# A change to a kernel

A Trainium2 kernel in raw Bass. Each change is traced through the code before it is run; then its result is given, and at the end why.

## The inputs

The reference program's inputs, by name, type and shape:

~~~text
x: float32 [3125, 128]
src: int32 [100000]
dst: int32 [100000]
edge_weight: float32 [100000]
L0_gnn_W1: float32 [3, 128, 128]
L0_gnn_b1: float32 [3, 128]
L0_gnn_W2: float32 [3, 128, 128]
L0_gnn_b2: float32 [3, 128]
L0_gnn_gamma: float32 [3, 128]
L0_gnn_beta: float32 [3, 128]
L1_gnn_W_in: float32 [128, 32]
L1_gnn_b_in: float32 [32]
L1_gnn_Wl0: float32 [32, 128]
L1_gnn_bl0: float32 [128]
L1_gnn_Wr0: float32 [32, 128]
L1_gnn_br0: float32 [128]
L1_gnn_att0: float32 [4, 32]
L1_gnn_bo0: float32 [128]
L1_gnn_g0: float32 [128]
L1_gnn_be0: float32 [128]
L1_gnn_Wl1: float32 [128, 128]
L1_gnn_bl1: float32 [128]
L1_gnn_Wr1: float32 [128, 128]
L1_gnn_br1: float32 [128]
L1_gnn_att1: float32 [4, 32]
L1_gnn_bo1: float32 [128]
L1_gnn_g1: float32 [128]
L1_gnn_be1: float32 [128]
L1_gnn_Wl2: float32 [128, 128]
L1_gnn_bl2: float32 [128]
L1_gnn_Wr2: float32 [128, 128]
L1_gnn_br2: float32 [128]
L1_gnn_att2: float32 [4, 32]
L1_gnn_bo2: float32 [128]
L1_gnn_g2: float32 [128]
L1_gnn_be2: float32 [128]
L1_gnn_W_out: float32 [128, 128]
L1_gnn_b_out: float32 [128]
L2_gnn_hyperedge_weight: float32 [625]
L2_gnn_W: float32 [128, 128]
L2_gnn_b: float32 [128]
L3_gnn_mW1: float32 [257, 128]
L3_gnn_mb1: float32 [128]
L3_gnn_mW2: float32 [128, 128]
L3_gnn_mb2: float32 [128]
L3_gnn_uW1: float32 [256, 128]
L3_gnn_ub1: float32 [128]
L3_gnn_ln_g: float32 [128]
L3_gnn_ln_b: float32 [128]
L3_gnn_uW2: float32 [128, 128]
L3_gnn_ub2: float32 [128]
~~~

## The kernel

This version passes the check below. Parts that the changes do not touch are left out, as marked.

~~~python
from contextlib import ExitStack
from itertools import count
import concourse.bass as bass
from concourse import mybir
F32 = mybir.dt.float32
BF16 = mybir.dt.bfloat16
F16 = mybir.dt.float16
I32 = mybir.dt.int32
ALU = mybir.AluOpType
ACT = mybir.ActivationFunctionType
AX_X = mybir.AxisListType.X
N = 3125
E = 100000
D = 128
HYPER = 625
HEADS, HID = 4, 32
P = 125
WIN = N // P
TILES = E // P
# ... lines 20 to 22 left out
QUADS = TILES // HALF
RING = 20
STAGES = RING // HALF
HELD = 18
TEAMS = QUADS + WIN - 1
BLOCKS = 14
BSTEPS = TEAMS // BLOCKS
BT = BSTEPS * HALF
SIDE_BLOCKS = BLOCKS // 2
GROUP = BSTEPS // 4
# ... lines 33 to 35 left out
STEPS = TEAMS * HALF
PAIR = 2 * HALF
LOOPS = TEAMS // 2
AHEAD = 4
PAD = STEPS + AHEAD * HALF
ACCW = D + 2 * HEADS + 1
ROW = D + HEADS
# ... lines 43 to 61 left out
SIDE = 2 * CHUNK
FIELDS = 6
COLS = FIELDS * SIDE
UNIT = 16
FIVE = 5
LANES = 128
GIVING = 9
GIVERS = GIVING * HALF
EXTRA = LANES - P
SHARE = GIVING + 1
ALONE = P - EXTRA * GIVERS
# ... lines 73 to 77 left out
class Link:
    def __init__(self, eng, sem):
        self.eng, self.sem, self.n = eng, sem, 0
    def __call__(self, ins):
        ins.then_inc(self.sem, 1)
        self.n += 1
        self.eng.wait_ge(self.sem, self.n)
def each(ap, n):
# ... lines 86 to 92 left out
class Scope:
    stages = count()
    def __init__(self, nc):
        self.nc, self.ctx, self.stage, self.used = nc, ExitStack(), next(Scope.stages), []
# ... lines 97 to 99 left out
    def __exit__(self, *a):
        self.ctx.close()
        if self.used:
            rest = list(self.nc.free_semaphores)
# ... lines 104 to 106 left out
    def sb(self, name, shape, dt=F32):
        return self.ctx.enter_context(self.nc.sbuf_tensor(f"{name}_{self.stage}", shape, dt))
    def ps(self, name, shape, dt=F32):
        return self.ctx.enter_context(self.nc.psum_tensor(f"{name}_{self.stage}", shape, dt))
    def sem(self, name):
        self.used.append(self.nc.alloc_semaphore(f"{name}_{self.stage}"))
# ... lines 113 to 118 left out
def wide(eng, dst, src, sem):
    for lo, hi in PIECES:
        eng.dma_start(dst[lo:hi], src[lo:hi]).then_inc(sem, 16)
def load(nc, pairs):
    with Scope(nc) as sc:
# ... lines 124 to 126 left out
        def _(sp):
            for dst, src in pairs:
                sp.dma_start(dst, src, allow_slow_non_contiguous=dst.shape[0] * dst.shape[-1] < 1000).then_inc(loaded, 16)
            sp.wait_ge(loaded, 16 * len(pairs))
def fetch_all(sp, pairs, sem):
    for dst, src in pairs:
        sp.dma_start(dst, src, allow_slow_non_contiguous=dst.shape[0] * dst.shape[-1] < 1000).then_inc(sem, 16)
    if pairs:
        sp.wait_ge(sem, 16 * len(pairs))
# ... lines 136 to 145 left out
        bank = sc.ps("bank", [128, GROUPS, 512])
# ... lines 147 to 161 left out
        bank = sc.ps("bank", [128, GROUPS, 512])
# ... lines 163 to 176 left out
def linear_nodes(nc, terms, bias, dst, onto=False):
    with Scope(nc) as sc:
        bank = sc.ps("bank", [128, GROUPS, 512])
# ... lines 180 to 190 left out
        def _(dve):
            for g in range(GROUPS):
                n = len(windows(g))
                dve.wait_ge(summed, g + 1)
                got = bank[0:P, g, 0:n * D].rearrange("p (w f) -> p w f", f=D)
# ... lines 196 to 204 left out
        bank = sc.ps("bank", [128, GROUPS, 512])
# ... lines 206 to 232 left out
        link(dve.scalar_tensor_tensor(out=half, in0=half, scalar=0.25, in1=half, op0=ALU.mult, op1=ALU.mult))
# ... lines 234 to 237 left out
        link(dve.scalar_tensor_tensor(out=self.off[:, :], in0=self.mean[:, :], scalar=-1.0, in1=self.rstd[:, :], op0=ALU.mult, op1=ALU.mult))
# ... lines 239 to 245 left out
def normalize(nc, y, eps, before=None, store=None, loads=()):
# ... lines 247 to 285 left out
        bank = sc.ps("bank", [128, GROUPS, 512])
# ... lines 287 to 336 left out
def prime(eng, *pairs):
    for pair in pairs:
        for sem in pair:
            eng.sem_inc(sem, 1)
def before(i, unit=1):
# ... lines 342 to 346 left out
def hold(eng, sem, value, held_up):
    eng.wait_ge(sem, value)
    eng.sem_inc(held_up, 1)
# ... lines 350 to 361 left out
def windows_of(nc, eng, g, k, n=AHEAD):
    return nc.values_load_multi_w_load_instructions(g.team_win[0:1, bass.ds(k + 1, n)], engines=(eng.engine,), min_val=0, max_val=WIN - 1,
                                                    skip_runtime_bounds_check_because="prepare counts them up from 0, one for each later window")[1]
# ... lines 365 to 367 left out
def add_sums(dve, g, i, p, sums, width, summed, added):
# ... lines 369 to 371 left out
    row = g.acc[:, bass.ds(w, 1), 0:width]
    dve.tensor_tensor(row, row, sums[:, p:p + 1, 0:width], ALU.add).then_inc(added[p], 1)
# ... lines 374 to 383 left out
def neighbour_sums(nc, g, table, y):
    width = D + 1
    with Scope(nc) as sc:
# ... lines 387 to 391 left out
        sums = sc.ps("sums", [P, 2, 512])
# ... lines 393 to 429 left out
def begin(eng, *sems):
    for sem in sems:
        eng.sem_inc(sem, AHEAD)
def after(k, lag=0):
# ... lines 434 to 456 left out
def pass_wide(nc, sp, g, table, rows, now, lone, lone_in, staged, rows_in, given, here, kept, step_done, held_up):
    early = ALONE // 2 + 1
    assert HELD >= GIVING + SHARE - 1 and RING - HELD <= GIVING - 6
    def stage(n, group):
        sp.dma_start(now[:, n, :], g.tile_src[:, bass.ds(HALF * HALF * group, HALF * HALF)]).then_inc(staged[n], 16)
    def free(quad):
        last = sp.value_load(g.quad_done[0:1, bass.ds(quad, 1)], min_val=1 + AHEAD, max_val=TEAMS + AHEAD)
        sp.wait_ge(step_done, last)
# ... lines 465 to 469 left out
    def fetch_alone(share, q, lo, hi):
        _, at = nc.values_load_multi_w_load_instructions(lone[0:1, bass.ds(ALONE * share + lo, hi - lo)], engines=(sp.engine,), min_val=0, max_val=N - 1,
                                                         skip_runtime_bounds_check_because="sources are nodes")
# ... lines 473 to 493 left out
    sp.sem_inc(kept, RING)
    for n in range(STAGES):
        stage(n, n)
    first = (SHARE * HALF - 1) * P + EXTRA * GIVERS
    sp.dma_start(lone.rearrange("p (h k) -> p h k", k=ALONE), g.src.rearrange("(a h l) -> a h l", a=1, l=SHARE * HALF * P)[:, :, first:first + ALONE]).then_inc(lone_in, 16)
    sp.wait_ge(lone_in, 16)
    quads(0)
    with sp.Fori(1, QUADS // RING) as i:
        quads(i)
    for n in range(STAGES):
        sp.wait_ge(staged[n], landed(QUADS // RING))
def pass_quads(sp, g, now, staged, rows_in, here, kept, step_done, held, picks=(), lead=0, fetch=None, fetched=None, fetching=None):
    def stage(n, group):
        sp.dma_start(now[:, n, :], g.tile_src[0:P, bass.ds(HALF * HALF * group, HALF * HALF)]).then_inc(staged[n], 16)
    def free(quad):
        last = sp.value_load(g.quad_done[0:1, bass.ds(quad, 1)], min_val=1 + AHEAD, max_val=TEAMS + AHEAD)
        sp.wait_ge(step_done, last)
        sp.sem_inc(kept, 1)
    def quads(i):
        for q in range(RING):
            if q >= held or not isinstance(i, int):
                free(RING * i + q - held)
# ... lines 516 to 523 left out
            if q % HALF == HALF - 1:
                stage(q // HALF, STAGES * i + STAGES + q // HALF)
    sp.sem_inc(kept, RING)
    for n in range(STAGES):
        stage(n, n)
    quads(0)
    with sp.Fori(1, QUADS // RING) as i:
        quads(i)
    for n in range(STAGES):
        sp.wait_ge(staged[n], landed(QUADS // RING))
def step_quads(nc, eng, g, k):
    def four(t, most):
        return nc.values_load_multi_w_load_instructions(t[0:1, bass.ds(k, AHEAD)], engines=(eng.engine,), min_val=0, max_val=most,
# ... lines 537 to 547 stand in the diff
    slots = [nc.s_assert_within(v, 0, RING - 1, skip_runtime_bounds_check_because="prepare takes it modulo the ring") for v in got[0::2]]
    return list(zip(slots, got[1::2]))
class Steps:
    def __init__(self, eng, sem, base=0):
        self.eng, self.sem, self.base, self.n = eng, sem, base, 0
# ... lines 553 to 555 left out
    def join(self):
        self.eng.wait_ge(self.sem, self.base + self.n)
# ... lines 558 to 560 left out
def attention(nc, g, table, xl, xr, ft, own_att, own_logit):
    SOFT = 37
    with Scope(nc) as sc:
        rows = sc.sb("rows", [LANES, RING, HALF, ROW])
        now = sc.sb("now", [LANES, STAGES, HALF * HALF], I32)
        lone = sc.sb("lone", [1, QUADS // SHARE * ALONE], I32)
# ... lines 567 to 571 left out
        places = (BT * HEADS, 2 * HALF * HEADS, 2 * HALF * ACCW)
        ends_at = [sum(places[:n + 1]) for n in range(len(places))]
        assert ends_at[-1] <= 2 * PAD
        logit, bent, values = (g.both.bitcast(F32)[:, e - n:e] for n, e in zip(places, ends_at))
# ... lines 576 to 592 left out
        slot = sc.sb("slot", [1, P])
        fade = sc.sb("fade", [P, HEADS])
        warmed = sc.sb("warmed", [P, 1])
        zp = sc.ps("zp", [P, 2, HALF, 256])
        sums = sc.ps("sums", [P, 2, 512])
        turn = sc.ps("turn", [128, 2, 512])
        assert max(HEADS * BT, 2 * BT + 2 * HEADS) <= 256 and 256 + D <= 512
        factor = turn[0:P, 1, 256:256 + D]
        turned_weights = turn[0:P, 0, 0:HEADS * BT].rearrange("p (h s) -> p s h", h=HEADS)
        held_up_too = sc.sem("held_up_too")
        names = ("held_up", "warm", "own_ready", "step", "soft", "here", "kept", "spread", "added", "reduced", "scaled", "summed")
        held_up, warm, own_ready, step, soft, here, kept, spread, added, reduced, scaled, summed = (sc.sem(x) for x in names)
        names = ("made", "tailed", "weighted", "closed", "accd", "turned", "ends_ready", "ends_turned", "carry_ready", "carry_turned", "shifted", "exped", "weights_turned", "faded")
        made, tailed, weighted, closed, accd, turned, ends_ready, ends_turned, carry_ready, carry_turned, shifted, exped, weights_turned, faded = (sc.sem(x) for x in names)
        rows_in = [sc.sem(f"rows_in{q}") for q in range(RING)]
        lone_in, fetching = sc.sem("lone_in"), sc.sem("fetching")
        given = [sc.sem(f"given{n}") for n in range(RING // SHARE)]
# ... lines 610 to 619 left out
        def _(act):
# ... lines 621 to 633 left out
            def weigh(b):
                act.wait_ge(shifted, b + 1)
                act.activation(weight[:, :, :], weight[:, :, :], ACT.Exp).then_inc(exped, 1)
                act.wait_ge(weights_turned, b + 1)
                act.activation(fade[:, :], sums[:, 0, 256:256 + HEADS], ACT.Exp).then_inc(faded, 1)
                act.wait_ge(soft, SOFT * b + SOFT)
# ... lines 640 to 659 left out
            last = TEAMS - BSTEPS
# ... lines 661 to 672 left out
        def _(pe):
# ... lines 674 to 692 left out
            def softmax(b, more=True):
                hold(pe, summed, after(BSTEPS * b + BSTEPS - 1), held_up_too)
                for h in range(HEADS):
                    ins = pe.transpose(turn[0:BT, 0, h * P:(h + 1) * P], logit[:, :, h], g.ident[0:P, 0:P])
                ins.then_inc(turned, 1)
                hold(pe, ends_ready, b + 1, held_up_too)
                for k in range(2):
                    ins = pe.transpose(turn[0:HEADS, 1, k * BT:(k + 1) * BT], ends[:, k, :], g.ident[0:BT, 0:BT])
                ins.then_inc(ends_turned, 1)
                hold(pe, carry_ready, b + 1, held_up_too)
                for k in range(2):
                    ins = pe.transpose(turn[0:BT, 1, 2 * BT + k * HEADS:2 * BT + (k + 1) * HEADS], carry_t[:, k, :], g.ident[0:HEADS, 0:HEADS])
                ins.then_inc(carry_turned, 1)
                ws = windows_of(nc, pe, g, BSTEPS * b + BSTEPS + 1) if more else None
                hold(pe, exped, b + 1, held_up_too)
                for n, t in enumerate((weight, mx)):
                    for h in range(HEADS):
                        pe.transpose(turn[0:P, n, h * BT:(h + 1) * BT], t[:, h, :], g.ident[0:BT, 0:BT])
                pe.matmul(sums[:, 0, 256:256 + HEADS], slot[:, :], delta[:, :], start=True, stop=True).then_inc(weights_turned, 1)
                return ws
            def four_steps(b, i, ws=None):
                for q in range(AHEAD):
                    k = BSTEPS * b + AHEAD * i + q
                    if q or not (isinstance(i, int) and i == 0):
                        sum_rows(k - BSTEPS - 1, (q - 1) % AHEAD)
                    if ws is None:
                        ws = windows_of(nc, pe, g, k + 1)
                    spread_rows(k + 1, GROUP * b + i + (q + 1) // AHEAD, (q + 1) % AHEAD, ws[q])
            pe.wait_ge(own_ready, 1)
            spread_rows(0, 0, 0, windows_of(nc, pe, g, 0, 2)[0])
            with pe.Fori(0, GROUP) as i:
# ... lines 724 to 726 left out
            with pe.Fori(1, BLOCKS) as b:
                four_steps(b, 0, softmax(b - 1))
                with pe.Fori(1, GROUP) as i:
                    four_steps(b, i)
                sum_rows(BSTEPS * b - 1, AHEAD - 1)
            softmax(BLOCKS - 1, more=False)
            with pe.Fori(0, GROUP) as i:
                for q in range(AHEAD):
                    sum_rows(TEAMS - BSTEPS + AHEAD * i + q, q)
        @block.vector
        def _(dve):
            begin(dve, added, scaled, reduced, summed, weighted, accd)
            link = Link(dve, step)
            link(dve.tensor_copy(factor, own_att))
            for w in range(0, WIN, FIVE):
                left = xl[:, w:w + FIVE, :]
                for part in range(3):
                    link(dve.tensor_copy(parts[:, part, w:w + FIVE, :], left))
                    if part < 2:
                        link(dve.tensor_tensor(rest[:, :, :], left, parts[:, part, w:w + FIVE, :], ALU.subtract))
                    left = rest[:, :, :]
            dve.sem_inc(own_ready, 1)
            for w in range(0, WIN, FIVE):
                five = slice(w, w + FIVE)
                link(dve.tensor_tensor(rest[:, :, :], xl[:, five, :], xr[:, five, :], ALU.add))
                link(dve.scalar_tensor_tensor(out=rest[:, :, 0:D], in0=rest[:, :, 0:D], scalar=0.0, in1=rows_of(factor, FIVE), op0=ALU.max, op1=ALU.mult))
                link(dve.tensor_reduce(own_logit[:, five, :], rest[:, :, 0:D].rearrange("p w (h c) -> p w h c", h=HEADS), AX_X, ALU.add))
                link(dve.tensor_tensor(own_logit[:, five, :], own_logit[:, five, :], rest[:, :, D:ROW], ALU.add))
            link(dve.memset(g.acc[:, :, :], 0.0))
            link(dve.memset(state[:, :], -BIG))
# ... lines 757 to 763 stand in the diff
                dve.tensor_tensor(z[:, p, :, :], zp[:, p, :, 0:ROW], rows[0:P, bass.ds(at, 1), :, :].rearrange("p a j f -> p (a j) f"), ALU.add).then_inc(added, 1)
                yield
                dve.wait_ge(added, after(k))
                dve.scalar_tensor_tensor(out=z[:, p, :, 0:D], in0=z[:, p, :, 0:D], scalar=0.0, in1=rows_of(factor, HALF), op0=ALU.max, op1=ALU.mult).then_inc(scaled, 1)
                yield
                dve.wait_ge(scaled, after(k))
                dve.tensor_reduce(bent[:, p, :, :], z[:, p, :, 0:D].rearrange("p j (h c) -> p j h c", h=HEADS), AX_X, ALU.add).then_inc(reduced, 1)
                yield
                dve.wait_ge(reduced, after(k))
                dve.tensor_tensor(logit[:, s, :], bent[:, p, :, :], z[:, p, :, D:ROW], ALU.add).then_inc(summed, 1)
            def weigh(c, i, q, at):
                dve.wait_ge(closed, after(c, 2))
                dve.tensor_tensor(values[:, q % 2, :, 0:D].rearrange("p j (h c) -> p j h c", h=HEADS),
                                  rows[0:P, bass.ds(at, 1), :, 0:D].rearrange("p a j (h c) -> p (a j) h c", h=HEADS),
                                  turned_weights[:, bass.ds(HALF * AHEAD * i + HALF * q, HALF), :].unsqueeze(3).broadcast_to([P, HALF, HEADS, HID]), ALU.mult).then_inc(weighted, 1)
            def add_team(c, q, w):
                dve.wait_ge(closed, after(c))
# ... lines 781 to 787 stand in the diff
                s(dve.tensor_copy(brk[:, :], breaks))
                dve.wait_ge(turned, b + 1)
                got = lambda h: turn[0:BT, 0, h * P:(h + 1) * P]
                for h in range(HEADS):
                    s.run(dve.tensor_tensor_scan(fwd[:, h, :], brk[:, 0:P], got(h), -BIG, ALU.add, ALU.max))
                    s.run(dve.tensor_tensor_scan(mx[:, h, ::-1], brk[:, 1:P + 1][:, ::-1], got(h)[:, ::-1], -BIG, ALU.add, ALU.max))
# ... lines 794 to 800 left out
                s.run(dve.tensor_tensor_scan(run[:, 0, :], up, turn[0:HEADS, 1, 0:BT], state[:, 0:1], ALU.add, ALU.max))
# ... lines 802 to 813 left out
                        s.run(dve.scalar_tensor_tensor(out=mx[:, h, :], in0=reach, scalar=carry[:, side, h:h + 1], in1=mx[:, h, :], op0=ALU.add, op1=ALU.max))
                    s.join()
                s.run(dve.tensor_tensor(weight[:, :, :], turn[0:BT, 0, 0:HEADS * P].rearrange("p (h n) -> p h n", h=HEADS), mx[:, :, :], ALU.subtract))
                s.run(dve.tensor_tensor(delta[:, :], carry[0:1, 0, :], mx[0:1, :, 0], ALU.subtract))
                s.run(dve.tensor_scalar(slot[:, :], g.iota[0:1, :], g.slot[0:1, bass.ds(BT * b, 1)], None, ALU.is_equal))
# ... lines 819 to 824 stand in the diff
                s.run(dve.tensor_tensor(tail[:, :, HEADS:2 * HEADS], turn[0:P, 1, 0:HEADS * BT].rearrange("p (h s) -> p s h", h=HEADS), each(first, HEADS), ALU.mult))
                s.run(dve.tensor_copy(tail[:, :, 2 * HEADS:2 * HEADS + 1], first.unsqueeze(2)))
                w = window_of(dve, g, BSTEPS * b)
                dve.wait_ge(faded, b + 1)
# ... lines 829 to 832 left out
                s.run(dve.tensor_tensor(acc[:, D + HEADS:D + 2 * HEADS], acc[:, D + HEADS:D + 2 * HEADS], sums[:, 0, 256:256 + HEADS], ALU.subtract))
                s.join()
                assert s.n == SOFT, s.n
            with dve.Fori(0, GROUP) as i:
                sources = step_places(nc, dve, g, AHEAD * i)
# ... lines 838 to 877 stand in the diff
def message_sums(nc, g, table, at, pa, pb):
    width = D + 1
    halves = ((0, 13), (13, WIN))
    steps = 2 * AHEAD
    assert MORE == SET * SETS and SETS < TEAMS // steps - 2 and len(OFTEN) % 2 == 0 and 3 * D <= 512 and SET * P <= 512 and N <= 2 * (N - FIVE * D)
    with Scope(nc) as sc:
        rows = sc.sb("rows", [P, RING, HALF, D])
        now = sc.sb("now", [P, STAGES, HALF * HALF], I32)
# ... lines 886 to 890 left out
        left = at[:, N - FIVE * D:N].rearrange("p (w f) -> p w f", f=D)
        nodes = sc.sb("nodes", [P, WIN])
        srcs = sc.sb("srcs", [P, SET * P], F16)
        hot_n = at.bitcast(BF16)[0:P, 0:WIN * P].rearrange("p (w e) -> p w e", e=P)
        flat = pb[0:P, :, :].rearrange("p w f -> p (w f)")
        places = (2 * HALF * D, 2 * HALF * width, 2 * D)
        ends_at = [sum(places[:n + 1]) for n in range(len(places))]
        z, values, picked = (flat[:, e - n:e] for n, e in zip(places, ends_at))
# ... lines 899 to 902 left out
        sums = sc.ps("sums", [P, 2, 512])
# ... lines 904 to 911 left out
        rows_in = [sc.sem(f"rows_in{q}") for q in range(RING)]
# ... lines 913 to 927 left out
        def _(act):
            begin(act, made, active)
            prime(act, stored)
            def load_spread(k, q, quad):
                act.wait_ge(spread, after(k, AHEAD))
                act.dma_start(hot_t[0:P, q, :], g.hots_t[bass.ds(k, 1), :, :].rearrange("a p n -> (a p) n")).then_inc(hot_t_in[q], 16)
                act.dma_start(hot_t[P:P + 3, q, :], g.ew_rows[:, bass.ds(HALF * P * quad, HALF * P)]).then_inc(ew_in[q], 16)
# ... lines 935 to 963 left out
            def batch(b, storing=True, laying=True, loading=True, late=None, last=False):
                for i in range(2):
                    first = steps * b + AHEAD * i
# ... lines 967 to 1061 left out
        def _(dve):
# ... lines 1063 to 1075 left out
            def point(t, j, r):
# ... lines 1077 to 1079 left out
                dve.tensor_tensor(hot_n[:, lo:hi, :], src, each(nodes[:, lo:hi], P), ALU.is_equal).then_inc(noded, 1)
# ... lines 1081 to 1103 left out
            def add_team(k, p, w):
                dve.wait_ge(summed, after(k))
                dve.wait_ge(accd, after(k, 1))
                row = g.acc[:, bass.ds(w, 1), 0:width]
                dve.tensor_tensor(row, row, sums[:, p:p + 1, 0:width], ALU.add).then_inc(accd, 1)
            def add_rows(k, p, quad, slot):
                dve.wait_ge(here, (quad & 255) + 1)
                dve.wait_ge(spread, after(k))
                dve.wait_ge(active, after(k, 2))
                dve.tensor_tensor(z[:, p, :, :], zp[:, p, :, :], rows[:, bass.ds(slot, 1), :, :].rearrange("p a j f -> p (a j) f"), ALU.add).then_inc(added, 1)
            def batch(b, first=False, pointing=True, more=True, evicting=True, late=None):
                for i in range(2):
                    k0 = steps * b + AHEAD * i
                    quads, slots = step_quads(nc, dve, g, k0)
# ... lines 1118 to 1145 left out
def take_sums(dve, bank, chunks, plus, out, taken=None):
    for k, n in chunks:
        at = slice(512 * k, 512 * k + n)
# ... lines 1149 to 1154 left out
def scatter_to_sources(nc, g, table, y, out, plus, first=None):
    wide = N + 1
    chunks = [(k, min(512, N - 512 * k)) for k in range((N + 511) // 512)]
    with Scope(nc) as sc:
# ... lines 1159 to 1166 left out
        bank = sc.ps("bank", [128, len(chunks), 512])
# ... lines 1168 to 1191 left out
        def _(dve):
            with dve.If(many_pairs(dve, g)):
# ... lines 1194 to 1196 left out
                with dve.Fori(0, LOOPS) as i:
                    for p in range(2):
                        row = rows[:, p, :, :]
# ... lines 1200 to 1202 left out
                        for k in range(3):
                            dve.tensor_copy(parts[k][:, p, :, :], row).then_inc(cut[k][p], 1)
                            if k < 2:
                                dve.wait_ge(cut[k][p], done(i))
                                dve.tensor_tensor(row, row, parts[k][:, p, :, :], ALU.subtract).then_inc(left[k][p], 1)
# ... lines 1208 to 1246 left out
def count_pairs(nc, g, counts, loads):
    EIGHT, LEAD = 2 * AHEAD, AHEAD
    ROUNDS = TEAMS // EIGHT
    with Scope(nc) as sc:
# ... lines 1251 to 1258 left out
        bank = sc.ps("bank", [128, 2, 512])
# ... lines 1260 to 1379 left out
        def _(act):
# ... lines 1381 to 1383 left out
            def place(i, p):
# ... lines 1385 to 1410 left out
def sums_from_counts(nc, g, pairs, counts, weight, x, out, plus):
# ... lines 1412 to 1415 left out
    with Scope(nc) as sc:
# ... lines 1417 to 1428 left out
        bank = sc.ps("bank", [128, len(chunks), 512])
# ... lines 1430 to 1451 left out
        def _(dve):
# ... lines 1453 to 1455 left out
            for t in range(WIN + TOP - 1):
# ... lines 1457 to 1464 left out
                if t < WIN:
                    if t >= RISE:
                        dve.wait_ge(lower[1], t - RISE + 1)
                    if t == 0:
                        dve.tensor_copy(left[:, 0, :], counts[:, 0, :]).then_inc(owned, 1)
                    else:
                        dve.tensor_tensor(left[:, t % RISE, :], counts[:, t, :], counts[:, t - 1, :], ALU.subtract).then_inc(owned, 1)
# ... lines 1472 to 1538 left out
def cut_rows(dve, link, y, rest, parts, cut, count=WIN):
# ... lines 1540 to 1547 left out
def sums_to_sources(nc, g, table, pairs, y, out, plus=None, count=WIN, meanwhile=None):
    chunks = [(k, min(512, N - 512 * k)) for k in range((N + 511) // 512)]
    with Scope(nc) as sc:
        rest = sc.sb("rest", [P, WIN, D])
        parts = sc.sb("parts", [P, 3, WIN, D], BF16)
        counts = sc.sb("counts", [P, FIVE, COLS], BF16)
        zero = sc.sb("zero", [P, 512], BF16)
        bank = sc.ps("bank", [128, len(chunks), 512])
# ... lines 1556 to 1591 left out
def sums_to_hyperedges(nc, g, table, counts, counts_in, y):
    low = HYPER // P
    with Scope(nc) as sc:
# ... lines 1595 to 1600 left out
        sums = sc.ps("sums", [P, 2, 512])
# ... lines 1602 to 1604 left out
        at = lambda w: sums[:, w // 4, (w % 4) * D:(w % 4 + 1) * D]
# ... lines 1606 to 1619 left out
        def _(pe):
# ... lines 1621 to 1625 left out
            with pe.Fori(0, WIN // FIVE) as i:
                pe.wait_ge(cut, i + 1)
                for b in range(FIVE):
                    pe.wait_ge(copied[b], before(i))
                    for w in range(low):
                        ins = pe.transpose(turn[:, b, w, 0:P], counts[:, w, bass.ds(P * (FIVE * i + b), P)], ident[:, :])
                    ins.then_inc(turned[b], 1)
                for b in range(FIVE):
                    pe.wait_ge(copied[b], done(i))
                    for w in range(low):
                        for part in range(3):
                            ins = pe.matmul(at(w), counts_t[:, b, w * P:(w + 1) * P], parts[:, part, bass.ds(FIVE * i + b, 1), :].rearrange("p w f -> p (w f)"),
                                            start=False, stop=False, skip_group_check=True)
                    ins.then_inc(used[b], 1)
            pe.matmul(sums[:, 0, :], zero[:, 0:P], zero[:, :], start=False, stop=True, skip_group_check=True)
            pe.matmul(at(4), zero[:, 0:P], zero[:, 0:D], start=False, stop=True, skip_group_check=True).then_inc(finished, 1)
        @block.scalar
        def _(act):
            prime(act, copied)
            with act.Fori(0, WIN // FIVE) as i:
# ... lines 1646 to 1652 left out
def prepare(nc, g, sc, src, dst, edge_weight, x, nodes):
# ... lines 1654 to 1657 left out
    g.many = sc.sb("many", [1, 1], I32)
    g.slot = sc.sb("slot", [P, PAD])
    g.first = sc.sb("first", [P, PAD])
# ... lines 1661 to 1663 left out
    g.both = sc.sb("both", [P, 2 * PAD], I32)
    unit = g.both[:, 0:PAD]
    g.src_unit, g.src_lo = (g.both.bitcast(F32)[:, n * PAD:(n + 1) * PAD] for n in range(2))
    g.weight = sc.sb("weight", [P, WIN])
    g.beyond = sc.sb("beyond", [P, WIN])
    steps = sc.sb("steps", [P, TEAMS + 2], I32)
# ... lines 1670 to 1676 stand in the diff
    g.picked_src = nc.dram_tensor("picked_src", (PICKS + PER, P), F16, kind="Internal").ap()
    g.more_src = nc.dram_tensor("more_src", (MORE, P), F16, kind="Internal").ap()
    g.src = src
    g.more_rows = nc.dram_tensor("more_rows", (MORE, P, D), F32, kind="Internal").ap()
    g.ew_rows = nc.dram_tensor("ew_rows", (3, E), BF16, kind="Internal").ap()
    g.tile_src = nc.dram_tensor("tile_src", (LANES, TILES + RING * HALF), I32, kind="Internal").ap()
    with Scope(nc) as s1:
        rlen = E // RROWS
        LATER = WIN - 1
        src_i = s1.sb("src_i", [RROWS, rlen], I32)
        dst_i = s1.sb("dst_i", [RROWS, rlen], I32)
        pre_i = s1.sb("pre_i", [RROWS, rlen], I32)
# ... lines 1689 to 1697 left out
        bound, later = s1.sb("bound", [LATER, 1]), s1.sb("later", [LATER, 1])
# ... lines 1699 to 1702 left out
        team_past, quad_past = s1.sb("team_past", [LATER, TEAMS], BF16), s1.sb("quad_past", [LATER, QUADS], BF16)
# ... lines 1704 to 1706 left out
        got = s1.sb("got", [P, STEPS])
        from_ = s1.sb("from", [P, STEPS])
# ... lines 1709 to 1712 left out
        win = s1.sb("win", [P, TEAMS])
        tile_src = s1.sb("tile_src", [P, TILES + RING * HALF], I32)
        quad = s1.sb("quad", [P, TEAMS])
        slot = s1.sb("slot_", [P, TEAMS])
# ... lines 1717 to 1719 left out
        with Scope(nc) as s2:
# ... lines 1721 to 1724 left out
            bank = s2.ps("bank", [P, 8, 512])
# ... lines 1726 to 1731 left out
            def _(sp):
# ... lines 1733 to 1742 left out
                for e in range(EXTRA):
                    first = (SHARE * HALF - 1) * P + GIVERS * e
                    sp.dma_start(g.tile_src[P + e, 0:TILES].rearrange("(h t) -> h t", t=SHARE * HALF),
                                 src.rearrange("(h l) -> h l", l=SHARE * HALF * P)[:, first:first + SHARE * HALF]).then_inc(kept, 16)
                    sp.dma_start(g.tile_src[P + e, TILES:].rearrange("(a t) -> a t", a=1), src[0:RING * HALF].rearrange("(a t) -> a t", a=1)).then_inc(kept, 16)
# ... lines 1748 to 1782 left out
            def _(dve):
# ... lines 1784 to 1799 left out
                last = dst_row[:, rlen - 1:rlen]
# ... lines 1801 to 1818 left out
                link(dve.tensor_scalar(start[:, :], start[:, :], -ROUND, float(QUADS - 1), ALU.add, ALU.min))
                link(dve.tensor_tensor(begins[:, :], start[:, :], later[:, :], ALU.add))
                link(dve.tensor_scalar(team_past[:, :], teams[0:LATER, :], begins[:, :], None, ALU.is_ge))
                link(dve.tensor_scalar(quad_past[:, :], teams[0:LATER, 0:QUADS], start[:, :], None, ALU.is_ge))
# ... lines 1823 to 1828 left out
                link(dve.tensor_copy(win[:, :], teams_past))
                link(dve.scalar_tensor_tensor(out=over[:, :], in0=quads_past, scalar=float(1 + AHEAD), in1=teams[:, 0:QUADS], op0=ALU.add, op1=ALU.add))
                by_team = tile[:, :].rearrange("p (t j) -> p t j", j=HALF)
                link(dve.scalar_tensor_tensor(out=by_team, in0=each(win[:, :], HALF), scalar=-float(HALF), in1=by_team, op0=ALU.mult, op1=ALU.add))
# ... lines 1833 to 1839 left out
                link(dve.tensor_copy(g.team_win[:, 1:TEAMS + 1], win[0:1, :]))
                link(dve.tensor_tensor(quad[:, :], teams[:, :], win[:, :], ALU.subtract))
# ... lines 1842 to 1849 left out
                link(dve.tensor_copy(g.step_quad[:, 0:TEAMS], quad[32:33, :]))
                link(dve.tensor_copy(g.step_quad[:, TEAMS:TEAMS + 1], quad[32:33, TEAMS - 1:TEAMS]))
                link(dve.tensor_scalar(slot[:, :], quad[:, :], -(RING - 1) / 2, 1.0 / RING, ALU.add, ALU.mult))
                link(dve.tensor_scalar(slot[:, :], slot[:, :], ROUND, None, ALU.add))
                link(dve.tensor_scalar(slot[:, :], slot[:, :], -ROUND, None, ALU.add))
# ... lines 1855 to 1862 stand in the diff
                link(dve.tensor_copy(pair[:, :, 0], slot[0:1, :]))
                link(dve.tensor_copy(pair[:, 0:2, 1], win[0:1, 0:2]))
                link(dve.tensor_copy(pair[:, 2:TEAMS, 1], win[0:1, 0:TEAMS - 2]))
                def two(t):
                    return t.rearrange("p (h s) -> p h s", h=2)
                dve.wait_ge(picked, 1)
                link(dve.tensor_copy(two(got[:, :]), bank[:, 0:2, 0:half]))
                link(dve.scalar_tensor_tensor(out=g.slot[:, 0:STEPS].rearrange("p (t j) -> p t j", j=HALF), in0=each(win[:, :], HALF), scalar=-float(P),
                                              in1=got[:, :].rearrange("p (t j) -> p t j", j=HALF), op0=ALU.mult, op1=ALU.add))
                dve.sem_inc(slotted, 1)
                link(dve.tensor_scalar(valid[:, :], g.slot[:, 0:STEPS], 0.0, None, ALU.is_ge))
                link(dve.scalar_tensor_tensor(out=valid[:, :], in0=g.slot[:, 0:STEPS], scalar=float(P), in1=valid[:, :], op0=ALU.is_lt, op1=ALU.mult))
                link(dve.scalar_tensor_tensor(out=g.key[:, 0:STEPS], in0=got[:, :], scalar=1.0, in1=valid[:, :], op0=ALU.add, op1=ALU.mult))
# ... lines 1876 to 1878 left out
                lo, key, field = g.src_lo[:, 0:STEPS], g.src_key[:, 0:STEPS], got[:, :]
# ... lines 1880 to 1889 left out
                link(dve.tensor_copy(two(g.first[:, 0:STEPS]), bank[:, 4:6, 0:half]))
# ... lines 1891 to 1930 left out
def prepare_runs(nc, g, sc, loads):
# ... lines 1932 to 1938 left out
    with Scope(nc) as s1:
# ... lines 1940 to 1943 left out
        bank = s1.ps("bank", [128, 8, 512])
# ... lines 1945 to 1964 left out
        def _(dve):
# ... lines 1966 to 1986 left out
            up, joint = (t[:, :, :].rearrange("p b s -> p (b s)") for t in (g.whole_up, g.joint))
# ... lines 1988 to 1998 left out
def layer0(nc, g, a, x, table, pairs):
    with Scope(nc) as sc:
# ... lines 2001 to 2009 left out
        with Scope(nc) as s1:
            counts = s1.sb("counts", [P, WIN, SIDE])
# ... lines 2012 to 2024 left out
def node_layer(nc, g, ft, ht, w1, w2, cols, dst, onto=False):
# ... lines 2026 to 2029 left out
    with Scope(nc) as sc:
# ... lines 2031 to 2033 left out
        bank = sc.ps("bank", [128, 8, 512])
        names = ("step", "first", "active", "second", "biased", "stats_ready", "var_ready", "std_ready", "ranged", "scaled", "scaled_too", "turned")
        step, first, active, second, biased, stats_ready, var_ready, std_ready, ranged, scaled, scaled_too, turned = (sc.sem(x) for x in names)
        block = sc.block()
        def evict(copy, q):
            n = len(windows(q))
            rows, got = dst[:, 4 * q:4 * q + n, 0:D], bank[0:P, q, 0:n * D].rearrange("p (w f) -> p w f", f=D)
            copy(rows, got)
        @block.tensor
        def _(pe):
            for q in range(GROUPS + 1):
                if q < GROUPS:
                    if q >= 4:
                        pe.wait_ge(active, q - 3)
                    pe.matmul(bank[:, 2 * q % 8, 0:span(q)], w1, ft[:, part(q)], start=True, stop=True).then_inc(first, 1)
# ... lines 2049 to 2063 left out
        def _(act):
            for q in range(GROUPS):
                act.wait_ge(first, q + 1)
# ... lines 2067 to 2102 left out
def attention_rows(nc, g, i, k, ft, w, att_w, bias, late, own, table, xr, xl, loads):
    per = 3
    groups = [range(v, min(v + per, WIN)) for v in range(0, WIN, per)]
    with Scope(nc) as sc:
        mixed = sc.sb("mixed", [D, D])
        bank = sc.ps("bank", [128, 8, 512])
# ... lines 2109 to 2120 left out
        def _(dve):
# ... lines 2122 to 2131 left out
            for n, vs in enumerate(groups + groups):
# ... lines 2133 to 2135 left out
                got = bank[0:P, n % 8, 0:len(vs) * ROW].rearrange("p (w f) -> p w f", f=ROW)
# ... lines 2137 to 2151 left out
class Weights1:
# ... lines 2153 to 2158 left out
        self.win = sc.sb("win", [128, HID])
# ... lines 2160 to 2168 left out
    def first(self):
# ... lines 2170 to 2189 left out
        self.row = sc.sb("row", [P, 3, D])
# ... lines 2191 to 2197 left out
def layer1(nc, g, a, x, table, weights, next_loads):
    with Scope(nc) as sc:
# ... lines 2200 to 2202 left out
        w, att_w, bias, late, win, wout, bin_, bout = weights.w, weights.att_w, weights.bias, weights.late, weights.win, weights.wout, weights.bin, weights.bout
# ... lines 2204 to 2276 left out
def layer2(nc, g, a, x, table, pairs, weights, next_loads):
    low = HYPER // P
    with Scope(nc) as sc:
# ... lines 2280 to 2286 left out
        last = sc.sb("last", [P, P])
        last_row = sc.sb("last_row", [P, D])
        counts = sc.sb("counts", [P, low, COLS], BF16)
# ... lines 2290 to 2304 left out
        scatter_to_sources(nc, g, table, he, ft, None, first=(g.weight[:, :], g.beyond[:, :]))
# ... lines 2306 to 2334 left out
        with Scope(nc) as s1:
# ... lines 2336 to 2340 left out
            def _(pe):
                pe.matmul(across[:, 0, 0:P], he[:, low - 1, :], last[:, :], start=True, stop=True).then_inc(spread, 1)
# ... lines 2343 to 2355 left out
        sums_to_sources(nc, g, table, pairs, he, ft, count=low, meanwhile=far_edges)
# ... lines 2357 to 2362 left out
def layer3(nc, g, a, x, table, out, weights):
    with Scope(nc) as sc:
        at = sc.sb("at", [128, N])
# ... lines 2366 to 2371 left out
        m1, u1, m2, u2, row, cols = weights.m1, weights.u1, weights.m2, weights.u2, weights.row, weights.cols
# ... lines 2373 to 2378 left out
            bank = s1.ps("bank", [128, GROUPS, 512])
# ... lines 2380 to 2399 left out
            bank = s1.ps("bank", [128, GROUPS, 512])
# ... lines 2401 to 2419 left out
def layer3_rows(nc, g, ft, m1, u1, m2, mb1, ub1, mb2, pa, pb, own, joint, each_edge, table, edge_row):
    with Scope(nc) as sc:
        m2_turned = sc.sb("m2_turned", [128, D])
        same = sc.sb("same", [128, P])
        bank = sc.ps("bank", [128, 8, 512])
# ... lines 2425 to 2450 left out
        def _(dve):
            link = Link(dve, step)
            link(dve.tensor_copy(same[:, :], mb2.to_broadcast([128, P])))
            for n, (term, q) in enumerate(stages):
                k = len(windows(q))
                dve.wait_ge(summed, n + 1)
                got = bank[0:P, q, 0:k * D].rearrange("p (w f) -> p w f", f=D)
                if term == 0:
                    dve.tensor_copy(pa[:, 4 * q:4 * q + k, :], got).then_inc(taken, 1)
                else:
                    dve.tensor_tensor((pb, own)[term - 1][0:P, 4 * q:4 * q + k, :], got, rows_of((mb1, ub1)[term - 1], k), ALU.add).then_inc(taken, 1)
# ... lines 2462 to 2470 left out
def program(nc, a, out, upto=4):
    table = nc.dram_tensor("node_table", (N, D), F32, kind="Internal").ap()
    rows = nc.dram_tensor("row_table", (N, ROW), F32, kind="Internal").ap()
# ... lines 2474 to 2477 left out
    pairs = nc.dram_tensor("pairs", (WIN, P, COLS), BF16, kind="Internal").ap()
# ... lines 2479 to 2514 left out
~~~

## The check

Each version is built for the chip and then run in the instruction-level simulator with its race detector on. The run must end, and the outputs must be finite and agree with the reference within bounds. A version can fail by a data race, a semaphore race, a deadlock, NaN or inf, wrong values, a read of memory that it has not written, or a refusal by the build. The simulator fills memory that was never written with NaN and refuses most reads of bytes that still belong to an earlier tile.

## Change 1, to the kernel above

~~~diff
--- before.py
+++ after.py
@@ -537,11 +537,10 @@
                                                         skip_runtime_bounds_check_because="prepare counts them from the step and its window")[1]
     return four(g.step_quad, QUADS - 1), four(g.step_slot, RING - 1)
 def step_places(nc, eng, g, k, n=AHEAD):
-    _, got = nc.values_load_multi_w_load_instructions(g.place[0:1, bass.ds(3 * k, 3 * n)], engines=(eng.engine,), min_val=0, max_val=QUADS - 1,
+    _, got = nc.values_load_multi_w_load_instructions(g.place[0:1, bass.ds(2 * k, 2 * n)], engines=(eng.engine,), min_val=0, max_val=QUADS - 1,
                                                       skip_runtime_bounds_check_because="prepare counts them from the step and its window")
-    slots = [nc.s_assert_within(v, 0, RING - 1, skip_runtime_bounds_check_because="prepare takes it modulo the ring") for v in got[1::3]]
-    wins = [nc.s_assert_within(v, 0, WIN - 1, skip_runtime_bounds_check_because="prepare counts them up from 0, one for each later window") for v in got[2::3]]
-    return list(zip(got[0::3], slots, wins))
+    slots = [nc.s_assert_within(v, 0, RING - 1, skip_runtime_bounds_check_because="prepare takes it modulo the ring") for v in got[1::2]]
+    return list(zip(got[0::2], slots))
 def step_pairs(nc, eng, g, k):
     _, got = nc.values_load_multi_w_load_instructions(g.pair[0:1, bass.ds(2 * k, 2 * AHEAD)], engines=(eng.engine,), min_val=0, max_val=WIN - 1,
                                                       skip_runtime_bounds_check_because="prepare takes slots modulo the ring and counts windows up from 0")
@@ -757,7 +756,7 @@
             link(dve.memset(carry_t[:, :, :], -BIG))
             def logits(k, i, q, source):
                 p, s = q % 2, bass.ds(HALF * AHEAD * i + HALF * q, HALF)
-                quad, at, _ = source
+                quad, at = source
                 dve.wait_ge(here, (quad & 255) + 1)
                 dve.wait_ge(spread, after(k))
                 dve.wait_ge(summed, after(k, 2))
@@ -781,7 +780,7 @@
                 dve.wait_ge(accd, after(c, 1))
                 row = g.acc[:, bass.ds(w, 1), 0:ACCW]
                 dve.tensor_tensor(row, row, sums[:, q % 2:q % 2 + 1, 0:ACCW], ALU.add).then_inc(accd, 1)
-            def softmax(b):
+            def softmax(b, meanwhile=None):
                 s = Steps(dve, soft, SOFT * b)
                 breaks, head, rear = (t[:, bass.ds(b, 1), :].rearrange("p b n -> p (b n)") for t in (g.brk, g.head_run, g.tail_run))
                 up, down, joint = (t[:, bass.ds(b, 1), :].rearrange("p b n -> p (b n)") for t in (g.whole_up, g.whole_down, g.joint))
@@ -819,6 +818,8 @@
                 s.join()
                 s(dve.tensor_scalar(delta[:, :], delta[:, :], g.joined[0:1, bass.ds(b, 1)], None, ALU.mult))
                 dve.sem_inc(shifted, 1)
+                if meanwhile is not None:
+                    meanwhile()
                 first = g.first[:, bass.ds(BT * b, BT)]
                 dve.wait_ge(weights_turned, b + 1)
                 s.run(dve.tensor_copy(tail[:, :, 0:HEADS], turned_weights))
@@ -838,40 +839,50 @@
                 for q in range(AHEAD):
                     for _ in logits(AHEAD * i + q, i, q, sources[q]):
                         pass
-            softmax(0)
-            def both(b, i):
-                first = isinstance(i, int) and i == 0
-                for q in range(AHEAD):
-                    k = BSTEPS * b + AHEAD * i + q
-                    c = k - BSTEPS
-                    if q == 0:
-                        sources = step_places(nc, dve, g, k)
-                    for stage, _ in enumerate(logits(k, i, q, sources[q])):
+            def both(b):
+                ahead = {}
+                def load_places(i):
+                    ahead["places", i] = step_places(nc, dve, g, BSTEPS * b + AHEAD * i)
+                def load_pairs(i):
+                    ahead["pairs", i] = step_pairs(nc, dve, g, BSTEPS * b + AHEAD * i - BSTEPS)
+                def first_logits():
+                    load_places(0)
+                    for stage, _ in enumerate(logits(BSTEPS * b, 0, 0, ahead["places", 0][0])):
                         if stage == 0:
-                            if q == 0:
-                                pairs = step_pairs(nc, dve, g, c)
-                            weigh(c, i, q, pairs[q][0])
-                        elif stage == 1 and (q > 1 or not first):
-                            add_team(c - 2, (q - 2) % AHEAD, pairs[q][1])
-            with dve.Fori(1, BLOCKS) as b:
-                both(b, 0)
-                with dve.Fori(1, GROUP) as i:
-                    both(b, i)
+                            load_pairs(0)
+                softmax(b - 1, meanwhile=first_logits)
+                weigh(BSTEPS * b - BSTEPS, 0, 0, ahead["pairs", 0][0][0])
+                for i in range(GROUP):
+                    for q in range(1 if i == 0 else 0, AHEAD):
+                        k = BSTEPS * b + AHEAD * i + q
+                        c = k - BSTEPS
+                        slot_of, window = ahead["pairs", i][q]
+                        for stage, _ in enumerate(logits(k, i, q, ahead["places", i][q])):
+                            if stage == 0:
+                                weigh(c, i, q, slot_of)
+                            elif stage == 1:
+                                if q > 1 or i > 0:
+                                    add_team(c - 2, (q - 2) % AHEAD, window)
+                                if i < GROUP - 1 and q == AHEAD - 2:
+                                    load_places(i + 1)
+                                if i < GROUP - 1 and q == AHEAD - 1:
+                                    load_pairs(i + 1)
                 ws = windows_of(nc, dve, g, BSTEPS * b - 2, 2)
                 for q in range(2):
                     add_team(BSTEPS * b - 2 + q, q + 2, ws[q])
-                softmax(b)
+            with dve.Fori(1, BLOCKS) as b:
+                both(b)
             last = TEAMS - BSTEPS
-            def close(i):
-                pairs = step_pairs(nc, dve, g, last + AHEAD * i)
+            pairs = []
+            softmax(BLOCKS - 1, meanwhile=lambda: pairs.append(step_pairs(nc, dve, g, last)))
+            for i in range(GROUP):
                 for q in range(AHEAD):
                     c = last + AHEAD * i + q
-                    weigh(c, i, q, pairs[q][0])
-                    if q > 1 or not isinstance(i, int):
-                        add_team(c - 2, (q - 2) % AHEAD, pairs[q][1])
-            close(0)
-            with dve.Fori(1, GROUP) as i:
-                close(i)
+                    weigh(c, i, q, pairs[i][q][0])
+                    if q > 1 or i > 0:
+                        add_team(c - 2, (q - 2) % AHEAD, pairs[i][q][1])
+                    if q == 2 and i < GROUP - 1:
+                        pairs.append(step_pairs(nc, dve, g, last + AHEAD * (i + 1)))
             ws = windows_of(nc, dve, g, TEAMS - 2, 2)
             for q in range(2):
                 add_team(TEAMS - 2 + q, q + 2, ws[q])
@@ -1670,7 +1681,7 @@
     g.team_win = steps[0:1, :]
     g.lane = sc.sb("lane", [P, 1])
     g.step_quad, g.step_slot, g.quad_done = steps[32:33, 0:TEAMS + 1], steps[64:65, 0:TEAMS + 1], steps[96:97, 0:QUADS]
-    g.place = sc.sb("place", [1, 3 * (TEAMS + 1)], I32)
+    g.place = sc.sb("place", [1, 2 * (TEAMS + 1)], I32)
     g.pair = sc.sb("pair", [1, 2 * TEAMS], I32)
     g.picked_rows = nc.dram_tensor("picked_rows", (PICKS, P, ROW), F32, kind="Internal").ap()
     g.features = nc.dram_tensor("features", (D, N), F32, kind="Internal").ap()
@@ -1855,8 +1866,8 @@
                 link(dve.scalar_tensor_tensor(out=slot[:, :], in0=slot[:, :], scalar=-float(RING), in1=quad[:, :], op0=ALU.mult, op1=ALU.add))
                 link(dve.tensor_copy(g.step_slot[:, 0:TEAMS], slot[64:65, :]))
                 link(dve.tensor_copy(g.step_slot[:, TEAMS:TEAMS + 1], slot[64:65, TEAMS - 1:TEAMS]))
-                place = g.place.rearrange("p (s k) -> p s k", k=3)
-                for k, row in enumerate((quad, slot, win)):
+                place = g.place.rearrange("p (s k) -> p s k", k=2)
+                for k, row in enumerate((quad, slot)):
                     link(dve.tensor_copy(place[:, 0:TEAMS, k], row[0:1, :]))
                     link(dve.tensor_copy(place[:, TEAMS:TEAMS + 1, k], row[0:1, TEAMS - 1:TEAMS]))
                 pair = g.pair.rearrange("p (s k) -> p s k", k=2)
~~~

### Trace

1. The hunks, in order.
 - `step_places` reads `g.place` with stride 2 in place of 3, and returns (quad, slot).
 - `logits` unpacks two values.
 - `softmax` in the DVE block takes `meanwhile`, called after `dve.sem_inc(shifted, 1)` and before `dve.wait_ge(weights_turned, b + 1)`.
 - `both` now runs `softmax(b - 1)` first, with `logits` of step BSTEPS*b inside it, then unrolls GROUP in Python. The close loop is unrolled too. Touched there, among others: `z`, `bent`, `logit`, `zp`, `turn`, `sums`, and semaphores `added`, `scaled`, `reduced`, `summed`, `weighted`, `accd`.
 - `g.place` shrinks to 2*(TEAMS+1), and `prepare` fills only quad and slot.

2. Sizes. HALF is in an unprinted line. E/P gives TILES = 800. With HALF = 4, QUADS = 200, TEAMS = 224, BSTEPS = 16, BT = 64, GROUP = 4. These divide evenly and `HEADS * BT` = 256 meets the printed assertion. Thus `turn[..., 0:HEADS*BT]` is columns 0 to 255.

3. Is the new `g.place` layout consistent? The writer uses `k=2` over `(quad, slot)`, filling entries 0 to 223 and entry 224. The reader takes `got[0::2]` as quads and `got[1::2]` as slots. Its last load in block 13 starts at step 208 + 12 = 220, reading words 440 to 447 of 450. That is in bounds and written. The window field had only been discarded by `quad, at, _`. Any other reader in omitted lines cannot be judged. This closes.

4. Is block order kept? Before: `softmax(0)`, then each b did block b and `softmax(b)`. Now trip b=1 does `softmax(0)`, trip 2 `softmax(1)`, trip 13 `softmax(12)`, and `softmax(BLOCKS - 1)` follows the loop. The same fourteen calls occur in the same order. `SOFT * b` still counts 37 per call, because `meanwhile` uses none of `s`.

5. Which steps are run? Trip 1: `logits(16, 0, 0, ...)` inside softmax, then `weigh(0, 0, 0, ...)`, then k = 17, c = 1. For i=0, q=2, k=18 and c=2, `add_team(0, 2-2, window)` uses pairs entry 2, whose window is `win[c-2]`. At i=1, q=0, c=4 it adds team 2 with index (0-2)%4 = 2. On the last, i=3, q=3, c=15 adds team 13, and the tail adds 14 and 15. A middle trip b=7 has k from 112 and c from 96, with the same counts. The close loop gives c = 208 to 223 with the final two teams 222 and 223. All are present once.

6. Are places and pairs loaded before use? `load_places(i + 1)` comes at q=2 and `load_pairs(i + 1)` at q=3 of group i, both before group i+1. `load_pairs(0)` happens at stage 0 of the early logits. In the close, `pairs.append` at q=2 fills pairs[i+1]. The names exist. Register pressure grows, since two groups of values can be live, but no printed line gives a limit that is exceeded.

7. Can the early logits deadlock? It waits on `spread, after(k)` with k=16b. For b ≥ 2, PE issues `spread_rows(k + 1, ...)` at k=16b-1 in `four_steps(b-1, ...)`, before `softmax(b - 1)`. For b=1 the corresponding line is in the omitted 724 to 726, though later calls spread only from 17 (`four_steps(1, 0)` calls k+1 = 17) and step 16 must therefore have come earlier. `here` for quad 16b was also awaited before `weigh(16b-16)` in the old order, so row recycling demands nothing new. `shifted` is incremented first, so ACT and PE proceed. No cycle appears.

8. Does writing `logit` early destroy what PE reads? The early step writes the first HALF columns of `logit`. PE transposes it and increments `turned`, and DVE passes `dve.wait_ge(turned, b + 1)` well before `meanwhile`. That write is ordered. The subtraction reading `turn` bank 0 is joined by `s.join()` before `shifted`, so the coming weights transpose into bank 0 is ordered too.

9. What PSUM does the early logits touch while PE works? The add reads `zp[:, 0]`, whose banks are not in the softmax transposes. The next stage is the `scalar_tensor_tensor` with `in1=rows_of(factor, HALF)`, and `factor = turn[0:P, 1, 256:256 + D]`. So DVE reads bank 1 of `turn`, partitions 0 to 124. `turn` is [128, 2, 512] fp32, and each 512 columns is one 2 KiB bank.

10. What does PE do then? After `dve.sem_inc(shifted, 1)`, ACT passes `act.wait_ge(shifted, b + 1)`, runs Exp and increments `exped`. PE passes `hold(pe, exped, b + 1, held_up_too)` and runs `pe.transpose(turn[0:P, n, h * BT:(h + 1) * BT], t[:, h, :], ...)`. For n=1 (`mx`) it writes bank 1 of `turn`, columns 0 to 255, partitions 0 to 124. Bytes are disjoint from `factor`, but bank and all four quadrants are shared.

11. Does a wait separate them? PE's chain from DVE goes only through `shifted`, which precedes the early logits. DVE's next wait on that PE work is `weights_turned`, after the early logits. The waits inside logits are `here`, `spread` for a step spread earlier, `summed`, `added` and `scaled`. None comes from these transposes, and the transposes await none of `scaled`. Nothing orders the `factor` read against the write of bank 1. The PSUM page of the Trainium skill states that TensorE writing and VectorE reading one bank and quadrant at once is a collision, even at disjoint columns.

12. Was it protected before? Formerly DVE, between `shifted` and `weights_turned`, issued nothing, and `factor` was read only in block steps, when PE ran `spread_rows` and `sum_rows`. The ends and carry transposes into bank 1 happen after `ends_ready` and `carry_ready`, earlier than `meanwhile`. The conflict is therefore new, and recurs for b = 1 to 13. The final softmax's `meanwhile` only loads pairs, so it is clean.

13. Remaining places. PE's matmul into `sums[:, 0, 256:...]` and ACT's read of it overlap only the early logits, which leave `sums` alone. `weigh` comes after the whole softmax and reads `turned_weights` after `weights_turned`. `z` parity 0 was last read by step 16b-2, whose `summed` is awaited through `after(k, 2)`.

14. Weighing. Layout, indices, counts and progress hold. The one fault is the unordered same-bank pair: DVE reading `factor` against PE transposing `mx`. The missing order exists on every schedule, while physical overlap depends on timing. The forecast is a reported PSUM bank conflict in the first attention pass, at b=1. The remaining doubt is whether the overlap is noticed, since the bytes differ and values would stay right in a simulator.

Verdict before the run: it fails with a data race (chance of passing: 17 in 100).

### Result

The version failed with a data race.

~~~text
PsumBankConflict: PSUM bank conflict (core 0): DVE READ(turn_25) and the earlier PE WRITE(turn_25) both use PSUM bank 7, partitions 0-31, and nothing orders them: the earlier instruction is PE instruction #5594 and engine DVE is only synchronized with PE instructions through #5586.
Prior Instruction I-10694 :  PE Matmult out=[dt.float32@turn_25_set+704:[[1024, 125], [1, 64]]] in=[dt.float32@ident_0_set:[[128, 64], [1, 64]], dt.float32@xl_19_set+1451:[[3300, 64], [1, 125]]] start_tensor_calc=True stop_tensor_calc=True is_transpose=True tile_size=(64, 128) tile_position=(0, 0) 
Current Instruction I-11628 : DVE TensorScalarPtr wait:S[added_25]>=R[DVE_tmp_11589] out=[dt.float32@z_25_set:[[1056, 125], [132, 4], [1, 128]]] in=[dt.float32@z_25_set:[[1056, 125], [132, 4], [1, 128]], 0, dt.float32@turn_25_set+768:[[1024, 125], [0, 4], [1, 128]]] op0=AluOpType.max reverse0=False op1=AluOpType.mult reverse1=False apply_transpose=False is_tensor_scalar_addr=False is_scalar_tensor_tensor=True is_tensor_tensor_scan=False negate_second_output=False  update:S[scaled_25]++1
~~~

## Trying a fix

Steps 9 to 11 found this: `turn_25_set+768` is `factor`, `+704` the last `mx` transpose, both PSUM bank 7; DVE knows PE only through #5586, not #5594. The repair must keep `factor` outside banks PE writes; `zp`, `sums` and `turn` fill PSUM, so SBUF.

~~~diff
--- before.py
+++ after.py
@@ -597,5 +597,5 @@
         turn = sc.ps("turn", [128, 2, 512])
         assert max(HEADS * BT, 2 * BT + 2 * HEADS) <= 256 and 256 + D <= 512
-        factor = turn[0:P, 1, 256:256 + D]
+        factor = sc.sb("factor", [P, D])[:, :]
         turned_weights = turn[0:P, 0, 0:HEADS * BT].rearrange("p (h s) -> p s h", h=HEADS)
         held_up_too = sc.sem("held_up_too")
~~~

Every read of `factor` now comes from SBUF, so the early logits touch no bank that the transposes write. The new tensor needs 512 bytes per partition; the shrunken `g.place` frees 225 words, 900 bytes, so space should suffice. Both inputs of the scaling start at partition 0. The remaining risk is a later conflict in the unrolled block or in left-out lines that the first stop hid; the traced waits make that less likely than a pass. Chance of passing: 84 in 100.

The patched version passed the check.

The pass confirms the cause and that the new tensor fits; the patched version was not run on a chip. The patch cures the fault, adds no wait, keeps the overlap and gives up 512 bytes of SBUF per partition. "The repair must keep `factor` outside banks PE writes" is too strong: the bank matters only where nothing orders the reads of `factor` against PE's writes. Waiting on `weights_turned` before the scaling would serve too, giving up part of the overlap.

## Why change 1 failed

The deciding rule, in the message and on the PSUM page of the Trainium skill, goes by bank and quadrant rather than by address. In the kernel before the change, the logits of blocks 1 to 13 followed the preceding softmax's wait on `weights_turned`.

A chip would be harmed when the accesses overlap: that page reports status 1004 and wrong data for TensorE-write with VectorE-read, even at disjoint columns.

The trace in hindsight. The forecast was right, by the true cause; steps 9 to 11 decided it.

Step 7, "`here` for quad 16b": the quad is the team less its window, and b = 13 would give 208 where QUADS is 200. Step 11 lists the waits without `reduced`, which `logits` also awaits; it orders no PE work either. Step 12, "`factor` was read only in block steps": the `own_logit` setup also reads it, through `rows_of(factor, FIVE)`. Step 13, "overlap only the early logits": ACT's read of `sums` follows `weights_turned`, so it can also overlap DVE's copies into `tail`, which come before `dve.wait_ge(faded, b + 1)`; those read `turn` and `g.first`, not `sums`, so no conflict follows.

Step 7 rested on left-out lines for the spread of step 16, and step 6 left the register limit open; the patched version's pass speaks for both. The first result settles step 14's doubt whether disjoint bytes are reported. The `25` in `turn_25` is the stage number of the first attention pass; the trip b = 1 is likely, and the message does not name it.

To carry over. When work is moved into the gap between a signal to another engine and the wait for its result, list every PSUM bank that work reads or writes, constants parked there included, and compare them by bank and quadrant with what other engines may read or write in that gap with nothing to order the two.
